# A change to a kernel

A Trainium2 kernel in raw Bass. Each change is traced through the code before it is run; then its result is given, and at the end why.

## The inputs

From the reference program:

~~~python
kernel_name = 'mk_gnn_resnorm_d2_gnn_r8_460da1'
~~~

The reference program's inputs, by name, type and shape:

~~~text
x: float32 [12500, 64]
src: int32 [400000]
dst: int32 [400000]
edge_attr_3: float32 [400000, 3]
L0_gnn_g: float32 [64, 192]
L0_gnn_mu: float32 [3, 3]
L0_gnn_sigma: float32 [3, 3]
L0_gnn_root_w: float32 [64, 64]
L0_gnn_bias: float32 [64]
L1_gnn_W_self1: float32 [64, 64]
L1_gnn_W_neigh1: float32 [64, 64]
L1_gnn_b1: float32 [64]
L1_gnn_W_self2: float32 [64, 64]
L1_gnn_W_neigh2: float32 [64, 64]
L1_gnn_b2: float32 [64]
~~~

## The kernel

This version passes the check below. Parts that the changes do not touch are left out, as marked.

~~~python
from contextlib import ExitStack
import concourse.bass as bass
from concourse import mybir
F32 = mybir.dt.float32
I32 = mybir.dt.int32
I16 = mybir.dt.int16
F16 = mybir.dt.float16
BF16 = mybir.dt.bfloat16
ALU = mybir.AluOpType
ACT = mybir.ActivationFunctionType
AX_X = mybir.AxisListType.X
P = 128
D = 64
K = 3
A = 3
TN = 125
LN_EPS = 1e-5
SIGMA_EPS = 1e-14
def gnn_kernel(nc, x, src, dst, attr, g, mu, sigma, root_w, bias, w_self1, w_neigh1, b1,
               w_self2, w_neigh2, b2, out):
    N = x.shape[0]
    E = src.shape[0]
    NT = N // TN
    NB = E // P
    CH = 125
    BC = NB // CH
    SB = 5
    NS = BC // SB
# ... lines 29 to 56 stand in the diff
        def sb(name, shape, dt=F32):
            return ctx.enter_context(nc.sbuf_tensor(name, shape, dt))
        def ps(name, shape):
            return ctx.enter_context(nc.psum_tensor(name, shape, F32))
        def sem(name):
            return ctx.enter_context(nc.semaphore(name))
        src_col = sb("src_col", [P, NB], I16)
        dst_col = sb("dst_col", [P, NB], I16)
        w_now = sb("w_now", [P, 2, K, BC])
        key_col = sb("key_col", [P, PB + PAD])
# ... lines 67 to 99 stand in the diff
        t_nat = [wide[0:CH, j * BC * P:(j + 1) * BC * P] for j in range(3)]
# ... lines 101 to 122 stand in the diff
        bias_t = sb("bias_t", [P, 3, D])
# ... lines 124 to 131 stand in the diff
        ptr = [[ps(f"ptr{s}{h}", [P, 512]) for h in range(2)] for s in range(2)]
        pout = [ps(f"pout{s}", [P, 512]) for s in range(2)]
        s_load = sem("s_load")
        s_src = sem("s_src")
        s_attr = sem("s_attr")
        s_const = sem("s_const")
        s_pre = sem("s_pre")
        s_sq = sem("s_sq")
        s_wexp = sem("s_wexp")
        s_nat = [sem(f"s_nat{f}") for f in range(7)]
        s_wdram = sem("s_wdram")
        s_first = sem("s_first")
# ... lines 144 to 158 stand in the diff
        s_wt = sem("s_wt")
        s_wp = sem("s_wp")
        s_tab = sem("s_tab")
        s_v = sem("s_v")
        s_table = sem("s_table")
        common = ("idx", "gath0", "gath1", "gfree", "local", "oh", "ohused", "added")
        sage = ("done", "a0", "a1", "afree0", "afree1", "dense", "split", "splitv")
        passes = [{k: sem(f"s{p}_{k}") for k in common + more} for p, more in enumerate((
            ("wg", "w0", "w1", "done"), sage, sage, (), ()))]
        common = ("catv", "tr", "eva", "mm", "z", "fin")
        epis = [{k: sem(f"e{p}_{k}") for k in common + more} for p, more in enumerate((
            ("x0", "x1", "evv", "keep", "finv", "fina"), ("cata",), ("cata", "finv", "fina")))]
        s_out = sem("s_out")
        s_tick = sem("s_tick")
        s_tickv = sem("s_tickv")
        block = ctx.enter_context(nc.Block())
        FIELDS = 7
        EV = [(k, min(4, BC - k)) for k in range(0, BC, 4)]
# ... lines 177 to 183 stand in the diff
                body(i * 2, 0, i)
                body(i * 2 + 1, 1, i)
                if after:
                    after()
            if n % 2:
                body(n - 1, 0, n // 2)
        def counter(eng, name):
            r = eng.alloc_register(name)
            eng.reg_mov(r, 0)
            return r
        def within(v, lo, hi, why):
            return nc.s_assert_within(v, lo, hi, skip_runtime_bounds_check_because=why)
        def number(eng, j, lo, hi):
            return eng.value_load(num_i[0:1, j:j + 1], min_val=lo, max_val=hi)
        T_N, Q2, Q3, BAD = range(4)
# ... lines 199 to 205 left out
        def epilogue_act(act, n):
            e = epis[n]
            last = 2 * D if n == 0 else 0
            def group(c, s, i):
# ... lines 210 to 226 left out
            if n != 1:
# ... lines 228 to 230 left out
                act.activation(stat[0:TN, 2, :], stat[0:TN, 1, :], ACT.Sqrt, bias=eps_t[0:TN, :],
                               scale=1.0 / D).then_inc(e["fina"], 1)
        def epilogue_dve(dve, n, link):
# ... lines 234 to 239 left out
            def group(c, s, i):
# ... lines 241 to 263 left out
            if n == 0:
                dve.wait_ge(e["keep"], NG + 2)
                nc.vector.tensor_tensor(a, a, b, ALU.add).then_inc(e["finv"], 1)
                dve.wait_ge(e["fina"], 1)
                link(nc.vector.tensor_tensor(a, b, c, ALU.add))
            else:
                link(nc.vector.tensor_tensor(a, a, b, ALU.add))
                dve.sem_inc(e["finv"], 1)
            link(nc.vector.tensor_reduce(stat[0:TN, 0, :], a, AX_X, ALU.add))
            link(nc.vector.tensor_scalar(stat[0:TN, 0, :], stat[0:TN, 0, :], 1.0 / D, None, ALU.mult))
            nc.vector.tensor_tensor(a, a, stat[0:TN, 0, :, None].broadcast_to([TN, NT, D]), ALU.subtract).then_inc(e["finv"], 1)
            dve.wait_ge(e["fina"], 2 if n == 0 else 1)
            dve.wait_ge(e["finv"], 2)
            nc.vector.tensor_reduce(stat[0:TN, 1, :], b, AX_X, ALU.add).then_inc(e["finv"], 1)
            dve.wait_ge(e["fina"], 3 if n == 0 else 2)
# ... lines 279 to 285 stand in the diff
                with sp.Fori(0, n, 1) as t:
                    for h in range(2):
                        sp.wait_ge(m[f"afree{h}"], t + 1)
# ... lines 289 to 291 left out
        def split_act(act, n):
# ... lines 293 to 296 left out
            act.sem_inc(m["split"], 1)
            for k in range(K):
                if k:
                    act.wait_ge(m["splitv"], k)
                act.copy(split[0:TN, :, k, :], feat if k == 0 else rest).then_inc(m["split"], 1)
        def split_dve(n, link):
# ... lines 303 to 309 left out
            e.wait_ge(m["split"], K + 1)
        @block.sync
        def _(sp):
            nat = lambda a: a.rearrange("(q e) -> q e", q=CH)
            sp.dma_start(dst_nat.bitcast(I32), nat(dst)).then_inc(s_load, 16)
            sp.dma_start(attr_nat.rearrange("p e a -> p (e a)"),
                         attr.rearrange("(q e) a -> q (e a)", q=CH)).then_inc(s_attr, 16)
            sp.dma_start(src_nat.bitcast(I32), nat(src)).then_inc(s_src, 16)
# ... lines 318 to 322 left out
                sp.dma_start(t[0:D, :], a).then_inc(s_wt, 16)
                sp.dma_start(t[D:P, :], b).then_inc(s_wt, 16)
            sp.wait_ge(s_evv, (len(evs) + 1) // 2)
# ... lines 326 to 335 stand in the diff
                sp.dma_start(w_now[:, s], w_dram[:, :, bass.ds(c * BC, BC)]).then_inc(passes[0][f"w{s}"], 16)
            pairs(sp, CH, load_w)
            xg = x.rearrange("(t p) d -> p t d", p=TN)
            e = epis[0]
            def load_x(c, s, i):
                sp.wait_ge(e["tr"], c + 1)
                sp.wait_ge(e["keep"], c + 1)
                sp.dma_start(cat[0:TN, s, :, 3 * D:4 * D],
                             xg[:, bass.ds(c * GT, GT), :]).then_inc(e[f"x{s}"], 16)
            pairs(sp, NG, load_x)
            sp.wait_ge(epis[0]["fin"], 1)
            sp.dma_start(table1.rearrange("(t p) d -> p t d", p=TN), acc[0:TN, :, 0:D]).then_inc(s_table, 16)
            load_counts(sp, passes[1])
            sp.wait_ge(epis[1]["fin"], 1)
            sp.dma_start(table2.rearrange("(t p) d -> p t d", p=TN), acc[0:TN, :, 2 * D:3 * D]).then_inc(s_table, 16)
            load_counts(sp, passes[2])
            sp.wait_ge(epis[2]["fin"], 1)
            sp.dma_start(out.rearrange("(t p) d -> p t d", p=TN), acc[0:TN, :, 0:D]).then_inc(s_out, 16)
            sp.wait_ge(s_out, 16)
        @block.gpsimd
        def _(pool):
            nc.gpsimd.iota(iota[:], pattern=[[1, P]], base=0, channel_multiplier=0,
                           allow_small_or_imprecise_dtypes=True).then_inc(s_const, 1)
            nc.gpsimd.iota(pidx[:], pattern=[[1, 1]], base=0, channel_multiplier=1,
                           allow_small_or_imprecise_dtypes=True).then_inc(s_const, 1)
            nc.gpsimd.iota(tile_base[:], pattern=[[TN, NT]], base=0, channel_multiplier=0,
# ... lines 362 to 368 stand in the diff
                    pool.wait_ge(m["gfree"], c + 1)
                    pool.sem_inc(s_tick, 1)
                    nc.gpsimd.tensor_copy(idx[:, s, :], src_col[:, bass.ds((c + first) * BC, BC)]).then_inc(m["idx"], 1)
                    pool.wait_ge(m["idx"], c + 1)
                    pool.sem_inc(s_tick, 1)
# ... lines 374 to 386 left out
        def _(act):
# ... lines 388 to 393 left out
            for j in range(K * A):
                if j:
                    act.wait_ge(s_sq, 2 * j)
                act.activation(sq_nat, attr_nat[:, :, j % A], ACT.Square,
                               bias=consts[0:CH, 0, j:j + 1]).then_inc(s_sq, 1)
            act.wait_ge(s_sq, 2 * K * A)
            for k in range(K):
                act.activation(w_nat[:, k, :], w_nat[:, k, :], ACT.Exp).then_inc(s_nat[4 + k], 1)
            for n, (f, k, m) in enumerate(evs):
                if n % 2:
                    evacuate(act, n, f, k, m, s_eva)
# ... lines 405 to 431 stand in the diff
                    split_act(act, n)
        @block.tensor
        def _(pe):
# ... lines 435 to 441 stand in the diff
            for n, (f, k, m) in enumerate(evs):
                if k == 0:
                    pe.wait_ge(s_nat[f], 1)
                if n >= 4:
                    pe.wait_ge(s_eva if n % 2 else s_evv, (n - 4) // 2 + 1)
                for j in range(m):
                    nq = nats[f].shape[0]
                    t = pe.transpose(banks[n % 4][:, j * nq:(j + 1) * nq],
                                     nats[f][:, (k + j) * P:(k + j + 1) * P], ident[0:nq, 0:nq])
# ... lines 451 to 465 stand in the diff
                def chunk(c, s, i):
                    many = pe.value_load(win_tab[0:1, 1, bass.ds(c + first, 1)], min_val=1, max_val=NT)
                    with pe.Fori(0, many, 1):
                        w = within(pe.snap(windows), 0, NT * CH, "windows so far")
                        if n:
                            pe.wait_ge(m[f"gath{s}"], 16 * BC * (i + 1))
                        pe.wait_ge(m["added"], within(pe.snap(adds), 0, NT * CH, "sums so far") + 1)
                        for t in range(NS):
                            if n == 0:
                                pe.wait_ge(m["wg"], c * NS + t + 1)
                            pe.wait_ge(m["oh"], w * NS + t + 1)
                            for b in range(SB):
                                moving = wgath[:, t * SB + b, :] if n == 0 else gath[:, s, t * SB + b, :]
                                mm = pe.matmul(sums[0:TN, 0:width], onehot[:, t, b, 0:TN], moving,
                                               start=(t == 0 and b == 0), stop=(t == NS - 1 and b == SB - 1))
# ... lines 481 to 507 stand in the diff
                    q3 = number(pe, Q3, 1, NT // LP + 2)
                    tiles = number(pe, T_N, 0, MOST)
                    with pe.Fori(0, q3, 1):
                        t = within(pe.snap(tile_no), 0, NT, "tiles so far")
                        with pe.If(t < tiles):
                            pe.wait_ge(m["split"], 4)
                            pe.wait_ge(m["added"], within(pe.snap(adds), 0, NT * CH, "sums so far") + 1)
                            for h in range(2):
                                pe.wait_ge(m[f"a{h}"], t * 16 + 16)
                                for q in range(HALF * h, HALF * h + HALF):
                                    mm = pe.matmul(cells[:, 0:K * D], tile_a[0:TN, q, :], split[0:TN, q, :, :],
                                                   start=(q == 0), stop=(q == SQ - 1))
                                mm.then_inc(m[f"afree{h}"], 1)
                            pe.reg_add(adds, adds, 1)
# ... lines 522 to 537 stand in the diff
                def group(c, s, i):
                    if n:
# ... lines 540 to 559 left out
        def _(dve):
            chain = [0]
            def link(ins):
                chain[0] += 1
                ins.then_inc(s_v, 1)
                dve.wait_ge(s_v, chain[0])
# ... lines 566 to 568 left out
            link(nc.vector.tensor_scalar(consts[:, 0, :], musig[:, 0, :], -1.0, None, ALU.mult))
            link(nc.vector.tensor_tensor(consts[:, 1, :], musig[:, 1, :], musig[:, 1, :], ALU.mult))
            dve.wait_ge(s_const, 3)
# ... lines 572 to 579 stand in the diff
            nc.vector.tensor_copy(src_nat, src_nat.bitcast(I32)).then_inc(s_nat[0], 1)
            d0, d1, d2 = (t[0:PC] for t in t_nat)
            whole = d1.bitcast(I16)[:, 0:BC * P]
# ... lines 583 to 596 left out
            for f in (2, 3):
                dve.sem_inc(s_nat[f], 1)
            for j in range(K * A):
                k, a = divmod(j, A)
                dve.wait_ge(s_sq, 2 * j + 1)
                if a == 0:
                    nc.vector.tensor_scalar(w_nat[:, k, :], sq_nat, consts[0:CH, 3, j:j + 1], None,
                                            ALU.mult).then_inc(s_sq, 1)
                else:
                    nc.vector.scalar_tensor_tensor(w_nat[:, k, :], sq_nat, consts[0:CH, 3, j:j + 1],
                                                   w_nat[:, k, :], ALU.mult, ALU.add).then_inc(s_sq, 1)
# ... lines 608 to 618 stand in the diff
                link(nc.vector.tensor_scalar(unused, first_dst, group_first[0:TN, j:j + 1], None, ALU.is_lt,
# ... lines 620 to 629 stand in the diff
            link(nc.vector.tensor_scalar(sq_t[0:CH], span[0:CH], 1.0 / TN, None, ALU.mult))
            link(nc.vector.tensor_copy(spi[0:CH], sq_t[0:CH]))
            link(nc.vector.tensor_copy(sq_t[0:CH], spi[0:CH]))
# ... lines 633 to 640 left out
            nc.vector.tensor_scalar(win[0:CH, 1:2], win[0:CH, 1:2], 1.0, None, ALU.add).then_inc(s_wp, 1)
            for n, (f, k, m) in enumerate(evs):
                if n % 2 == 0:
# ... lines 644 to 713 stand in the diff
                dve.sem_inc(m["gfree"], 2)
                dve.sem_inc(m["added"], 1)
                def chunk(c, s, i):
                    tile0 = dve.value_load(win_tab[0:1, 0, bass.ds(c + first, 1)], min_val=0, max_val=NT - 1)
                    many = dve.value_load(win_tab[0:1, 1, bass.ds(c + first, 1)], min_val=1, max_val=NT)
                    if n == 0:
                        dve.wait_ge(m[f"w{s}"], 16 * (i + 1))
                        dve.wait_ge(m[f"gath{s}"], 16 * BC * (i + 1))
                        for t in range(NS):
                            sl = slice(t * SB, (t + 1) * SB)
                            w = w_now[:, s, :, sl].rearrange("p k b -> p b k")
                            nc.vector.tensor_tensor(
                                wgath[:, sl, 0:K * D].rearrange("p b (k d) -> p b k d", k=K),
                                gath[:, s, sl, :][:, :, None, :].broadcast_to([P, SB, K, D]),
                                w[:, :, :, None].broadcast_to([P, SB, K, D]), ALU.mult).then_inc(m["wg"], 1)
                        dve.wait_ge(m["wg"], c * NS + NS)
                        dve.sem_inc(m["gfree"], 1)
                    with dve.Fori(0, many, 1) as w:
                        k = within(dve.snap(windows), 0, NT * CH, "windows so far")
                        tile = within(tile0 + w, 0, NT - 1, "tile0 + many <= NT")
                        nc.vector.tensor_scalar(local[:], dst_col[:, bass.ds((c + first) * BC, BC)],
                                                tile_base[:, bass.ds(tile, 1)], None,
                                                ALU.subtract).then_inc(m["local"], 1)
                        dve.wait_ge(m["local"], k + 1)
                        for t in range(NS):
                            nc.vector.tensor_tensor(
                                onehot[:, t, :, 0:TN],
                                iota[:, None, 0:TN].broadcast_to([P, SB, TN]),
                                local[:, t * SB:(t + 1) * SB, None].broadcast_to([P, SB, TN]),
                                ALU.is_equal).then_inc(m["oh"], 1)
                        dve.wait_ge(m["ohused"], k * NS + NS)
                        dve.wait_ge(m["added"], within(dve.snap(adds), 0, NT * CH, "sums so far") + 1)
                        a = acc[0:TN, bass.ds(tile, 1), lo:lo + width].rearrange("p t d -> p (t d)")
                        nc.vector.tensor_tensor(a, sums[0:TN, 0:width], a, ALU.add).then_inc(m["added"], 1)
                        dve.reg_add(windows, windows, 1)
                        dve.reg_add(adds, adds, 1)
# ... lines 750 to 756 stand in the diff
                m = passes[n]
                def dense_adds():
                    q3 = number(dve, Q3, 1, NT // LP + 2)
                    tiles = number(dve, T_N, 0, MOST)
                    with dve.Fori(0, q3, 1):
                        t = within(dve.snap(tile_no), 0, NT, "tiles so far")
                        with dve.If(t < tiles):
                            tile = within(t, 0, NT - 1, "below tiles")
                            dve.wait_ge(m["afree1"], t + 2)
                            dve.wait_ge(m["added"], within(dve.snap(adds), 0, NT * CH, "sums so far") + 1)
                            nc.vector.tensor_reduce(dense_sum[0:TN, :],
                                                    cells[0:TN, 0:K * D].rearrange("p (k d) -> p d k", k=K),
                                                    AX_X, ALU.add).then_inc(m["dense"], 1)
                            dve.wait_ge(m["dense"], t + 1)
                            a = acc[0:TN, bass.ds(tile, 1), D:2 * D].rearrange("p t d -> p (t d)")
                            nc.vector.tensor_tensor(a, a, dense_sum[0:TN, :], ALU.add).then_inc(m["added"], 1)
# ... lines 773 to 778 left out
                else:
                    split_dve(n, link)
                    link(nc.vector.memset(acc[0:TN, :, D:2 * D], 0.0))
                    for h in range(2):
                        dve.sem_inc(m[f"afree{h}"], 1)
# ... lines 784 to 802 stand in the diff
def kernel(**inputs):
    import numpy as np
# ... lines 805 to 817 left out
~~~

## The check

Each version is built for the chip and then run in the instruction-level simulator with its race detector on. The run must end, and the outputs must be finite and agree with the reference within bounds. A version can fail by a data race, a semaphore race, a deadlock, NaN or inf, wrong values, a read of memory that it has not written, or a refusal by the build. The simulator fills memory that was never written with NaN and refuses most reads of bytes that still belong to an earlier tile.

## Change 1, to the kernel above

~~~diff
--- before.py
+++ after.py
@@ -29,28 +29,30 @@
     GT = 4
     NG = NT // GT
     assert NT * TN == N and NB * P == E and CH * BC == NB and NS * SB == BC and NG * GT == NT
-    PC = 50
+    PC = 61
     PB = PC * BC
     PAD = 3
     GN = 5
     TG = TN // GN
-    PAIRS = CH // 2
     GP = 21
     NGT = TN * GP
     SQ = N // TN
     CW = SQ * GN
     KEY = 512
-    EXACT = 2048
-    SAFE = EXACT // (2 * P)
+    GB = 3
+    GI = 5
+    SLOTS = 3
     HALF = SQ // 2
-    MOST = 60
-    STORED = MOST + -(-2 * PAIRS // TG)
+    MOST = 58
+    STORED = MOST + -(-CH * GI // TG)
     LP = (CH - PC) // 2
-    assert CW <= KEY and NGT >= PAIRS * (TG * NT // PAIRS + 2) and (LP + 1) * 2 > CH - PC
+    Q2_MAX = -(-MOST * TG // (GI * CH))
+    assert CW <= KEY and NGT >= CH * GI * Q2_MAX and (LP + 1) * 2 > CH - PC and TG % GI == 0
+    assert GI * GB % SLOTS == 0
     AW = K * D + 1
     table1 = nc.dram_tensor("table_x1", [N, D], F32).ap()
     w_dram = nc.dram_tensor("edge_weights", [P, K, NB], F32).ap()
-    group_dram = nc.dram_tensor("group_table", [2, NGT], I32).ap()
+    group_dram = nc.dram_tensor("group_table", [NGT], I32).ap()
     counts = nc.dram_tensor("counts", [STORED, TN, SQ, P], F16).ap()
     table2 = nc.dram_tensor("table_h", [N, D], F32).ap()
     with ExitStack() as ctx:
@@ -67,33 +69,41 @@
         sp_col = sb("sp_col", [P, PB + PAD])
         acc = sb("acc", [P, NT, AW])
         gath = sb("gath", [P, 2, BC, D])
-        wide = sb("wide", [P, SQ * K * D // 2])
+        TILE = SQ * P // 2
+        wide = sb("wide", [P, BC * AW + 2 * TILE + 1])
+        stored = wide[:, BC * AW + 1:BC * AW + 1 + 2 * TILE].bitcast(F16) \
+            .rearrange("p (j s d) -> p j s d", j=2, s=SQ)
+        tile_a = stored[:, 1]
         wgath = wide[:, 0:BC * AW].rearrange("p (b a) -> p b a", b=BC)
         w_col = wide[:, 0:K * NB].rearrange("p (k b) -> p k b", k=K)
-        split = wide[:].bitcast(BF16).rearrange("p (s k d) -> p s k d", s=SQ, k=K)
-        tile_a = sb("tile_a", [P, SQ, P], F16)
-        cell_oh = sb("cell_oh", [P, 2, KEY], F16)
-        sp_oh = sb("sp_oh", [P, 2, P], F16)
-        iota_h = sb("iota_h", [P, KEY], F16)
-        zero_h = sb("zero_h", [P, P], F16)
-        key_base = sb("key_base", [P, 1])
+        split = wide[:, 0:SQ * K * D // 2].bitcast(BF16).rearrange("p (s k d) -> p s k d", s=SQ, k=K)
+        cell_oh = sb("cell_oh", [P, SLOTS, CW], F16)
+        small = cell_oh[:].rearrange("p n c -> p (n c)")[:, 0:2 * (5 * NT + D)].bitcast(F32)
+        stat = small[:, 0:4 * NT].rearrange("p (j t) -> p j t", j=4)
+        rcount = small[:, 4 * NT:5 * NT]
+        dense_sum = small[:, 5 * NT:5 * NT + D]
+        sp_oh = sb("sp_oh", [P, GI, GB, TN], F16)
+        iota_h = sb("iota_h", [P, CW], F16)
+        key_base = sb("key_base", [P, GI])
+        key_rel = sb("key_rel", [P, GI, GB])
+        one_col = sb("one_col", [P, 1])
         group_first = sb("group_first", [P, GP + 1])
         below = sb("below", [P, GP + 1])
-        gtab = sb("gtab", [P, 3, GP])
-        gtab_i = sb("gtab_i", [P, 2, GP], I32)
-        cell_max = sb("cell_max", [P, 2])
-        bad_col = sb("bad_col", [P, 1])
-        row = sb("row", [1, 3, P])
+        gtab = sb("gtab", [P, GP])
+        gtab_i = sb("gtab_i", [P, GP], I32)
+        bad_col = sb("bad_col", [P, 2])
         num = sb("num", [1, 8])
         num_i = sb("num_i", [1, 8], I32)
-        dense_sum = sb("dense_sum", [P, D])
         onehot = sb("onehot", [P, NS, SB, P])
+        flat_oh = onehot[:].rearrange("p n b c -> p (n b c)")
+        row = flat_oh[0:1, 0:4 * P].rearrange("o (j c) -> o j c", j=4)
+        steps = flat_oh[0:1, 4 * P:5 * P]
         idx = sb("idx", [P, 2, BC], I32)
         local = sb("local", [P, BC])
         acc_flat = acc[:].rearrange("p t a -> p (t a)")
         attr_nat = acc_flat[0:CH, 0:A * BC * P].rearrange("p (e a) -> p e a", a=A)
         w_nat = acc_flat[0:CH, A * BC * P:2 * A * BC * P].rearrange("p (k e) -> p k e", k=K)
-        ab = tile_a[:].rearrange("p s d -> p (s d)").bitcast(F32)
+        ab = wide[:, BC * AW + 1 + TILE:BC * AW + 1 + 2 * TILE]
         dst_nat = ab[0:CH, 0:BC * P]
         src_nat = ab[0:CH, BC * P:2 * BC * P]
         sq_nat = onehot[:].rearrange("p n b c -> p (n b c)")[0:CH, 0:BC * P]
@@ -101,22 +111,20 @@
         gflat = gath[:].rearrange("p s b d -> p (s b d)")
         first_dst = gflat[0:TN, 0:PB]
         unused = gflat[0:TN, BC * P // 2:BC * P // 2 + PB]
-        group_tab = acc[TN:TN + 1].rearrange("o t a -> o (t a)")[:, 0:2 * NGT].bitcast(I32) \
-            .rearrange("o (j g) -> o j g", j=2)
+        group_tab = acc[TN:TN + 1].rearrange("o t a -> o (t a)")[:, 0:NGT].bitcast(I32)
         assert 2 * A * BC * P <= NT * AW and PB <= BC * P // 2
         musig = sb("musig", [P, 2, K * A])
         consts = sb("consts", [P, 4, K * A])
         iota = sb("iota", [P, P])
         pidx = sb("pidx", [P, 1])
         ident = sb("ident", [P, P])
-        later = sb("later", [P, P])
         tile_base = sb("tile_base", [P, NT])
         span = sb("span", [P, 2])
         spi = sb("spi", [P, 2], I32)
         sq_t = sb("sq_t", [P, 2])
         fix = sb("fix", [P, 2])
         win = sb("win", [P, 2])
-        win_tab = sb("win_tab", [1, 3, P], I32)
+        win_tab = sb("win_tab", [1, 2, P], I32)
         cat = wide[:, 0:2 * GT * 2 * P].rearrange("p (s t c) -> p s t c", s=2, t=GT)
         catT = onehot[:].rearrange("p n b c -> p (n b c)")[:, 0:4 * GT * TN] \
             .rearrange("p (s h t q) -> p s h t q", s=2, h=2, t=GT)
@@ -124,8 +132,6 @@
         w0 = sb("w0", [P, 2, D])
         w1 = sb("w1", [P, D])
         w2 = sb("w2", [P, D])
-        rcount = sb("rcount", [P, NT])
-        stat = sb("stat", [P, 4, NT])
         eps_t = sb("eps_t", [P, 1])
         sums = ps("sums", [P, 512])
         cells = ps("cells", [P, 512])
@@ -144,15 +150,15 @@
         s_gdram = sem("s_gdram")
         s_gtab = sem("s_gtab")
         s_base = sem("s_base")
-        s_cready = sem("s_cready")
+        s_rel = sem("s_rel")
+        s_cell = sem("s_cell")
+        s_abs = sem("s_abs")
+        s_sp = sem("s_sp")
+        s_stored = sem("s_stored")
         s_cused = sem("s_cused")
-        s_cells = sem("s_cells")
         s_evac = sem("s_evac")
         s_aout = sem("s_aout")
-        s_cmax = sem("s_cmax")
         s_start = sem("s_start")
-        s_flag = sem("s_flag")
-        s_high = sem("s_high")
         s_tr = sem("s_tr")
         s_evv = sem("s_evv")
         s_eva = sem("s_eva")
@@ -177,7 +183,9 @@
         evs = [(f, k, m) for f in range(FIELDS) for k, m in EV]
         nats = [src_nat, dst_nat, t_nat[2][0:PC], t_nat[0][0:PC]] + [w_nat[:, k, :] for k in range(K)]
         cols = [src_col[:], dst_col[:], key_col[:, 0:PB], sp_col[:, 0:PB]] + [w_col[:, k, :] for k in range(K)]
-        firsts = [pout[0], pout[1], cells]
+        firsts = [pout[0], pout[1], cells, sums]
+        FB = 512 // PC
+        group_cells = [cells, pout[0], pout[1], ptr[0][0], ptr[0][1]]
         banks = [ptr[0][0], ptr[0][1], ptr[1][0], ptr[1][1]]
         def pairs(eng, n, body, after=None):
             with eng.Fori(0, n // 2, 1) as i:
@@ -279,7 +287,7 @@
             link(nc.vector.reciprocal(stat[0:TN, 3, :], stat[0:TN, 2, :]))
             nc.vector.tensor_tensor(a, a, stat[0:TN, 3, :, None].broadcast_to([TN, NT, D]), ALU.mult).then_inc(e["fin"], 1)
         def load_counts(sp, m):
-            sp.wait_ge(s_flag, 2)
+            sp.wait_ge(s_tab, 1)
             with sp.If(number(sp, BAD, 0, 1) < 1):
                 sp.wait_ge(m["split"], 1)
                 n = number(sp, T_N, 1, MOST)
@@ -326,10 +334,9 @@
             sp.wait_ge(s_eva, len(evs) // 2)
             sp.dma_start(w_dram, w_col).then_inc(s_wdram, 16)
             sp.wait_ge(s_gtab, 1)
-            for j in range(2):
-                sp.dma_start(group_dram[j].rearrange("(q g) -> q g", q=TN), gtab_i[0:TN, j, :]).then_inc(s_gdram, 16)
-            sp.wait_ge(s_gdram, 32)
-            sp.dma_start(group_tab, group_dram.rearrange("(o j) g -> o j g", o=1)).then_inc(s_gdram, 16)
+            sp.dma_start(group_dram.rearrange("(q g) -> q g", q=TN), gtab_i[0:TN, :]).then_inc(s_gdram, 16)
+            sp.wait_ge(s_gdram, 16)
+            sp.dma_start(group_tab, group_dram.rearrange("(o g) -> o g", o=1)).then_inc(s_gdram, 16)
             sp.wait_ge(s_wdram, 16)
             def load_w(c, s, i):
                 sp.wait_ge(passes[0]["gfree"], c + 1)
@@ -362,7 +369,7 @@
                            allow_small_or_imprecise_dtypes=True).then_inc(s_const, 1)
             nc.gpsimd.iota(group_first[0:TN, :], pattern=[[GN, GP + 1]], base=0, channel_multiplier=GN * GP,
                            allow_small_or_imprecise_dtypes=True).then_inc(s_const, 1)
-            nc.gpsimd.iota(iota_h[:], pattern=[[1, KEY]], base=0, channel_multiplier=0,
+            nc.gpsimd.iota(iota_h[:], pattern=[[1, CW]], base=0, channel_multiplier=0,
                            allow_small_or_imprecise_dtypes=True).then_inc(s_const, 1)
             def gather_chunks(m, n, first, many):
                 def gather(c, s, i):
@@ -405,27 +412,52 @@
             act.wait_ge(s_evv, (len(evs) + 1) // 2)
             act.wait_ge(s_eva, len(evs) // 2)
             act.wait_ge(s_start, 1)
-            column, tile_no, group_no = (counter(act, x) for x in ("column", "tile_no", "group_no"))
+            act.wait_ge(s_gdram, 32)
+            column, tile_no, half, group_no = (
+                counter(act, x) for x in ("column", "tile_no", "half", "group_no"))
+            first_block = [act.alloc_register(f"act_first{u}") for u in range(GI)]
             def store_groups():
-                q2 = number(act, Q2, 1, NGT // PAIRS)
+                q2 = number(act, Q2, 1, Q2_MAX)
                 with act.Fori(0, q2, 1):
-                    g = within(act.snap(group_no), 0, NGT, "as many groups as PAIRS * q2")
-                    j = within(act.snap(column), 0, TN - GN, "cleared at the end of a tile")
-                    act.wait_ge(s_cells, g + 1)
-                    act.copy(tile_a[0:TN, :, bass.ds(j, GN)],
-                             cells[0:TN, 0:CW].rearrange("p (s j) -> p s j", j=GN)).then_inc(s_evac, 1)
-                    act.reg_add(group_no, group_no, 1)
-                    act.reg_add(column, column, GN)
-                    with act.If(j >= TN - GN):
+                    g = within(act.snap(group_no), 0, NGT - GI, "GI * CH * q2 groups")
+                    j = within(act.snap(column), 0, TN - GI * GN, "cleared at the end of a tile")
+                    s = within(act.snap(half), 0, 1, "0 and 1 in turn")
+                    act.reg_load(first_block, group_tab[0:1, bass.ds(g, GI)])
+                    def source_one_hots(u):
+                        b = within(act.snap(first_block[u]), 0, PB - 1, "a block")
+                        act.wait_ge(s_cused, (g + u) * GB + GB)
+                        for i in range(GB):
+                            act.activation(sp_oh[:, u, i, :], iota_h[:, 0:TN], ACT.Abs,
+                                           bias=sp_col[:, bass.ds(b + i, 1)], scale=-1.0).then_inc(s_abs, 1)
+                        act.wait_ge(s_abs, (g + u) * GB + GB)
+                        act.activation(sp_oh[:, u], sp_oh[:, u], ACT.Relu, bias=one_col[:],
+                                       scale=-1.0).then_inc(s_sp, 1)
+                    def evacuate_cells(u):
+                        act.wait_ge(s_cused, (g + u) * GB + GB + GI * GB)
+                        act.copy(stored[0:TN, bass.ds(s, 1), :, bass.ds(j + u * GN, GN)]
+                                 .rearrange("p o s j -> p (o s) j"),
+                                 group_cells[u][0:TN, 0:CW].rearrange("p (s j) -> p s j", j=GN)).then_inc(s_evac, 1)
+                    source_one_hots(0)
+                    for u in range(1, GI):
+                        source_one_hots(u)
+                        evacuate_cells(u - 1)
+                    evacuate_cells(GI - 1)
+                    act.reg_add(group_no, group_no, GI)
+                    act.reg_add(column, column, GI * GN)
+                    with act.If(j >= TN - GI * GN):
                         t = within(act.snap(tile_no), 0, STORED - 1, "as many tiles as groups / TG")
-                        act.wait_ge(s_evac, g + 2)
+                        act.wait_ge(s_evac, g + 2 * GI)
+                        act.wait_ge(s_aout, t * 16 + 16)
                         act.dma_start(counts[bass.ds(t, 1)].rearrange("o p s d -> (o p) s d"),
-                                      tile_a[0:TN]).then_inc(s_aout, 16)
-                        act.wait_ge(s_aout, t * 16 + 16)
+                                      stored[0:TN, bass.ds(s, 1)].rearrange("p o s d -> p (o s) d")).then_inc(s_aout, 16)
                         act.reg_mov(column, 0)
                         act.reg_add(tile_no, tile_no, 1)
-            with act.Fori(0, PAIRS, 1):
+                        act.reg_mov(half, 1 - s)
+            with act.Fori(0, CH, 1):
                 store_groups()
+            act.wait_ge(s_evac, within(act.snap(group_no), 0, NGT, "groups so far") + GI)
+            act.wait_ge(s_aout, within(act.snap(tile_no), 0, STORED, "tiles so far") * 16 + 16)
+            act.sem_inc(s_stored, 1)
             for n in range(3):
                 epilogue_act(act, n)
                 if n < 2:
@@ -435,7 +467,7 @@
             pe.wait_ge(s_v, 4)
             pe.wait_ge(s_nat[1], 1)
             for k in range(BC):
-                t = pe.matmul(firsts[k // 10][0:TN, k % 10 * PC:(k % 10 + 1) * PC],
+                t = pe.matmul(firsts[k // FB][0:TN, k % FB * PC:(k % FB + 1) * PC],
                               dst_nat[0:PC, k * P:k * P + 1].broadcast_to([PC, TN]), ident[0:PC, 0:PC],
                               start=True, stop=True)
             t.then_inc(s_first, 1)
@@ -451,15 +483,16 @@
                 t.then_inc(s_tr, 1)
             pe.wait_ge(s_wp, 1)
             for o, c, r in ((sums[0:1, 0:P], win[0:CH, 0:1], ident), (sums[0:1, P:2 * P], win[0:CH, 1:2], ident),
-                            (sums[0:1, 2 * P:3 * P], win[0:CH, 1:2], later), (sums[0:1, 3 * P:4 * P], sq_t[0:CH, 1:2], ident),
+                            (sums[0:1, 2 * P:3 * P], sq_t[0:CH, 1:2], ident),
                             (cells[0:1, 0:P], span[0:CH, 0:1], ident), (cells[0:1, P:2 * P], span[0:CH, 1:2], ident),
-                            (cells[0:1, 2 * P:3 * P], bad_col[0:CH, :], ident)):
+                            (cells[0:1, 2 * P:3 * P], bad_col[0:CH, 0:1], ident),
+                            (cells[0:1, 3 * P:4 * P], bad_col[0:CH, 1:2], ident)):
                 t = pe.matmul(o[:, 0:CH], c, r[0:CH, 0:CH], start=True, stop=True)
             t.then_inc(s_wp, 1)
             pe.wait_ge(s_tab, 1)
-            windows, adds, pair_no, group_no, tile_no = (
-                counter(pe, x) for x in ("pe_windows", "pe_adds", "pe_pairs", "pe_groups", "pe_tiles"))
-            def sum_chunks(m, n, first, number_of, after=None):
+            windows, adds, group_no, tile_no = (
+                counter(pe, x) for x in ("pe_windows", "pe_adds", "pe_groups", "pe_tiles"))
+            def sum_chunks(m, n, first, number_of, after_chunk=None, after_pair=None):
                 width = AW if n == 0 else D
                 pe.reg_mov(windows, 0)
                 pe.reg_mov(adds, 0)
@@ -481,27 +514,24 @@
                             mm.then_inc(m["ohused"], 1)
                         pe.reg_add(windows, windows, 1)
                         pe.reg_add(adds, adds, 1)
-                pairs(pe, number_of, chunk, after)
-            pe.wait_ge(s_gdram, 48)
+                    if after_chunk:
+                        after_chunk()
+                pairs(pe, number_of, chunk, after_pair)
+            pe.wait_ge(s_gdram, 32)
             pe.wait_ge(s_start, 1)
             def count_groups():
-                q2 = number(pe, Q2, 1, NGT // PAIRS)
+                q2 = number(pe, Q2, 1, Q2_MAX)
                 with pe.Fori(0, q2, 1):
-                    g = within(pe.snap(group_no), 0, NGT - 1, "as many groups as PAIRS * q2")
-                    n2 = pe.value_load(group_tab[0:1, 1, bass.ds(g, 1)], min_val=1, max_val=PB)
-                    pe.wait_ge(s_evac, g + 1)
-                    pe.wait_ge(s_cready, within(pe.snap(pair_no), 0, PB + NGT, "pairs so far") * 4 + 2)
-                    pe.matmul(cells[0:TN, 0:CW], zero_h[:, 0:TN], iota_h[:, 0:CW], start=True, stop=False)
-                    with pe.Fori(0, n2, 1):
-                        k = within(pe.snap(pair_no), 0, PB + NGT, "pairs so far")
-                        for u in range(2):
-                            pe.wait_ge(s_cready, k * 4 + 2 * u + 2)
-                            pe.matmul(cells[0:TN, 0:CW], sp_oh[:, u, 0:TN], cell_oh[:, u, 0:CW],
-                                      start=False, stop=False).then_inc(s_cused, 1)
-                        pe.reg_add(pair_no, pair_no, 1)
-                    pe.matmul(cells[0:TN, 0:CW], zero_h[:, 0:TN], iota_h[:, 0:CW],
-                              start=False, stop=True).then_inc(s_cells, 1)
-                    pe.reg_add(group_no, group_no, 1)
+                    g = within(pe.snap(group_no), 0, NGT - GI, "GI * CH * q2 groups")
+                    for u in range(GI):
+                        pe.wait_ge(s_evac, g + u + 1)
+                        pe.wait_ge(s_sp, g + u + 1)
+                        for i in range(GB):
+                            n = u * GB + i
+                            pe.wait_ge(s_cell, g * GB + n + 2)
+                            pe.matmul(group_cells[u][0:TN, 0:CW], sp_oh[:, u, i, :], cell_oh[:, n % SLOTS, :],
+                                      start=(i == 0), stop=(i == GB - 1)).then_inc(s_cused, 1)
+                    pe.reg_add(group_no, group_no, GI)
             for n in range(3):
                 m = passes[n]
                 def dense_tiles():
@@ -522,16 +552,12 @@
                             pe.reg_add(tile_no, tile_no, 1)
                 if n == 0:
                     sum_chunks(m, n, 0, CH, count_groups)
-                    pe.wait_ge(m["done"], 1)
-                    pe.wait_ge(s_evac, within(pe.snap(group_no), 0, NGT, "groups so far") + 1)
-                    pe.matmul(cells[0:1, 0:TN], cell_max[0:TN, 0:1], ident[0:TN, 0:TN],
-                              start=True, stop=True).then_inc(s_high, 1)
+                    pe.wait_ge(s_stored, 1)
                 else:
-                    pe.wait_ge(s_flag, 2)
                     with pe.If(number(pe, BAD, 0, 1) > 0):
                         sum_chunks(passes[2 + n], n, 0, PC)
                     pe.reg_mov(tile_no, 0)
-                    sum_chunks(m, n, PC, CH - PC, dense_tiles)
+                    sum_chunks(m, n, PC, CH - PC, None, dense_tiles)
                 e = epis[n]
                 pe.wait_ge(s_wt, 16 * 11)
                 weights = [[w0[:, 0, :], w0[:, 1, :]], [w1[:]], [w2[:]]][n]
@@ -572,8 +598,7 @@
             nc.vector.tensor_scalar(consts[:, 2, :], consts[:, 1, :], SIGMA_EPS, -2.0, ALU.add, ALU.mult)
             nc.vector.memset(eps_t[:], LN_EPS)
             link(nc.vector.tensor_scalar(ident[:], iota[:], pidx[:, 0:1], None, ALU.is_equal))
-            nc.vector.reciprocal(consts[:, 3, :], consts[:, 2, :])
-            link(nc.vector.tensor_scalar(later[:], iota[:], pidx[:, 0:1], None, ALU.is_gt))
+            link(nc.vector.reciprocal(consts[:, 3, :], consts[:, 2, :]))
             dve.wait_ge(s_load, 16)
             nc.vector.tensor_copy(dst_nat, dst_nat.bitcast(I32)).then_inc(s_nat[1], 1)
             dve.wait_ge(s_src, 16)
@@ -608,11 +633,11 @@
             dve.wait_ge(s_sq, 2 * K * A)
             fall = sq_nat[:, 0:BC * P - 1]
             link(nc.vector.tensor_tensor(fall, dst_nat[:, 0:BC * P - 1], dst_nat[:, 1:BC * P], ALU.is_gt))
-            link(nc.vector.tensor_reduce(bad_col[0:CH], fall, AX_X, ALU.max))
+            link(nc.vector.tensor_reduce(bad_col[0:CH, 0:1], fall, AX_X, ALU.max))
             dve.wait_ge(s_first, 1)
-            for j in range(0, BC, 10):
-                c = min(10, BC - j) * PC
-                nc.vector.tensor_copy(first_dst[:, j * PC:j * PC + c], firsts[j // 10][0:TN, 0:c])
+            for j in range(0, BC, FB):
+                c = min(FB, BC - j) * PC
+                nc.vector.tensor_copy(first_dst[:, j * PC:j * PC + c], firsts[j // FB][0:TN, 0:c])
             dve.wait_ge(s_const, 5)
             link(nc.vector.memset(gtab[:], 0.0))
             for j in range(GP + 1):
@@ -620,10 +645,9 @@
                                              ALU.add, accum_out=below[0:TN, j:j + 1]))
             link(nc.vector.tensor_scalar(below[0:TN, :], below[0:TN, :], -1.0, 0.0, ALU.add, ALU.max))
             lo_b, hi_b = below[0:TN, 0:GP], below[0:TN, 1:GP + 1]
-            link(nc.vector.tensor_tensor(gtab[0:TN, 1, :], hi_b, lo_b, ALU.subtract))
-            link(nc.vector.tensor_scalar(gtab[0:TN, 1, :], gtab[0:TN, 1, :], 0.5, 1.1, ALU.mult, ALU.add))
-            link(nc.vector.tensor_copy(gtab_i[0:TN, 0, :], lo_b))
-            nc.vector.tensor_copy(gtab_i[0:TN, 1, :], gtab[0:TN, 1, :]).then_inc(s_gtab, 1)
+            link(nc.vector.tensor_tensor(gtab[0:TN, :], hi_b, lo_b, ALU.subtract))
+            link(nc.vector.tensor_reduce(bad_col[0:TN, 1:2], gtab[0:TN, :], AX_X, ALU.max))
+            nc.vector.tensor_copy(gtab_i[0:TN, :], lo_b).then_inc(s_gtab, 1)
             dve.wait_ge(s_nat[1], 1)
             nc.vector.tensor_reduce(span[0:CH, 0:1], dst_nat, AX_X, ALU.min)
             link(nc.vector.tensor_reduce(span[0:CH, 1:2], dst_nat, AX_X, ALU.max))
@@ -644,70 +668,72 @@
                     evacuate(dve, n, f, k, m, s_evv)
             dve.wait_ge(s_wp, 2)
             link(nc.vector.tensor_copy(win_tab[0:1, :, 0:CH],
-                                       sums[0:1, 0:3 * P].rearrange("o (j c) -> o j c", j=3)[:, :, 0:CH]))
+                                       sums[0:1, 0:2 * P].rearrange("o (j c) -> o j c", j=2)[:, :, 0:CH]))
             link(nc.vector.tensor_copy(row[0:1, :, 0:CH],
-                                       cells[0:1, 0:3 * P].rearrange("o (j c) -> o j c", j=3)[:, :, 0:CH]))
-            link(nc.vector.tensor_reduce(num[0:1, 4:5], sums[0:1, 3 * P:3 * P + PC], AX_X, ALU.max))
+                                       cells[0:1, 0:4 * P].rearrange("o (j c) -> o j c", j=4)[:, :, 0:CH]))
+            link(nc.vector.tensor_reduce(num[0:1, 4:5], sums[0:1, 2 * P:2 * P + PC], AX_X, ALU.max))
             link(nc.vector.tensor_scalar(num[0:1, 0:1], num[0:1, 4:5], 1.0, None, ALU.add))
             link(nc.vector.tensor_scalar(num[0:1, 7:8], num[0:1, 0:1], float(MOST), None, ALU.is_gt))
             link(nc.vector.tensor_scalar(num[0:1, 0:1], num[0:1, 0:1], float(MOST), None, ALU.min))
-            link(nc.vector.tensor_scalar(num[0:1, 1:2], num[0:1, 0:1], float(TG) / PAIRS, 1.3, ALU.mult, ALU.add))
-            link(nc.vector.tensor_scalar(num[0:1, 2:3], num[0:1, 0:1], 1.0 / LP, 1.3, ALU.mult, ALU.add))
+            for k, per in ((1, GI * CH / TG), (2, float(LP))):
+                link(nc.vector.tensor_scalar(steps[:], iota[0:1, :], per, None, ALU.mult))
+                link(nc.vector.tensor_scalar(steps[:], steps[:], num[0:1, 0:1], None, ALU.is_lt,
+                                             ALU.add, accum_out=num[0:1, k:k + 1]))
             link(nc.vector.tensor_tensor(row[0:1, 0, 0:CH - 1], row[0:1, 1, 0:CH - 1], row[0:1, 0, 1:CH], ALU.is_gt))
             link(nc.vector.tensor_reduce(num[0:1, 5:6], row[0:1, 0, 0:CH - 1], AX_X, ALU.max))
             link(nc.vector.tensor_reduce(num[0:1, 6:7], row[0:1, 2, 0:CH], AX_X, ALU.max))
             link(nc.vector.tensor_tensor(num[0:1, 3:4], num[0:1, 5:6], num[0:1, 6:7], ALU.max))
             link(nc.vector.tensor_tensor(num[0:1, 3:4], num[0:1, 3:4], num[0:1, 7:8], ALU.max))
-            link(nc.vector.tensor_copy(num_i[0:1, 0:3], num[0:1, 0:3]))
-            nc.vector.tensor_copy(num_i[0:1, 3:4], num[0:1, 3:4]).then_inc(s_tab, 1)
+            link(nc.vector.tensor_reduce(num[0:1, 5:6], row[0:1, 3, 0:TN], AX_X, ALU.max))
+            link(nc.vector.scalar_tensor_tensor(num[0:1, 3:4], num[0:1, 5:6], float(GB - 1), num[0:1, 3:4],
+                                                ALU.is_gt, ALU.max))
+            link(nc.vector.tensor_scalar(num[0:1, 6:7], num[0:1, 3:4], -1.0, 1.0, ALU.mult, ALU.add))
+            link(nc.vector.tensor_tensor(num[0:1, 0:1], num[0:1, 0:1], num[0:1, 6:7], ALU.mult))
+            nc.vector.tensor_copy(num_i[0:1, 0:4], num[0:1, 0:4]).then_inc(s_tab, 1)
             dve.wait_ge(s_tab, 1)
             dve.wait_ge(s_evv, (len(evs) + 1) // 2)
             dve.wait_ge(s_eva, len(evs) // 2)
+            dve.wait_ge(s_wdram, 16)
             nc.vector.memset(key_col[:, PB:PB + PAD], -1.0)
             nc.vector.memset(sp_col[:, PB:PB + PAD], 0.0)
-            nc.vector.memset(tile_a[:, :, TN:P], 0.0)
-            nc.vector.memset(zero_h[:], 0.0)
-            nc.vector.memset(key_base[:], 0.0)
-            link(nc.vector.memset(cell_max[:], 0.0))
+            nc.vector.memset(stored[:, 1, :, TN:P], 0.0)
+            nc.vector.memset(one_col[:], 1.0)
+            for u in range(GI):
+                nc.vector.memset(key_base[:, u:u + 1], float(u * KEY))
+            link(nc.vector.memset(stored[:, 0, :, TN:P], 0.0))
             dve.sem_inc(s_start, 1)
-            dve.sem_inc(s_evac, 1)
-            dve.sem_inc(s_cused, 2)
+            dve.sem_inc(s_evac, GI)
+            dve.sem_inc(s_cused, GI * GB)
+            dve.sem_inc(s_cell, 1)
             dve.sem_inc(s_base, 1)
-            dve.sem_inc(s_cmax, 1)
-            dve.wait_ge(s_gdram, 48)
+            dve.sem_inc(s_aout, 16)
+            dve.wait_ge(s_gdram, 32)
             dve.wait_ge(s_wdram, 16)
-            adds, windows, pair_no, group_no, tile_no, high_no = (
-                counter(dve, x) for x in ("adds", "windows", "pairs", "groups", "tiles", "high"))
+            adds, windows, group_no, bases, tile_no = (
+                counter(dve, x) for x in ("adds", "windows", "groups", "bases", "tiles"))
+            first_block = [dve.alloc_register(f"dve_first{u}") for u in range(GI)]
             def one_hots():
-                q2 = number(dve, Q2, 1, NGT // PAIRS)
-                with dve.Fori(0, q2, 1):
-                    g = within(dve.snap(group_no), 0, NGT - 1, "as many groups as PAIRS * q2")
-                    b0 = dve.value_load(group_tab[0:1, 0, bass.ds(g, 1)], min_val=0, max_val=PB - 1)
-                    n2 = dve.value_load(group_tab[0:1, 1, bass.ds(g, 1)], min_val=1, max_val=PB)
-                    with dve.Fori(0, n2, 1) as j:
-                        dve.wait_ge(s_base, g + 1)
-                        k = within(dve.snap(pair_no), 0, PB + NGT, "pairs so far")
-                        for u in range(2):
-                            b = within(b0 + j * 2 + u, 0, PB + PAD - 1, "the last block of a group, and two more")
-                            dve.wait_ge(s_cused, k * 2 + u + 1)
-                            nc.vector.tensor_scalar(sp_oh[:, u, 0:TN], iota_h[:, 0:TN], sp_col[:, bass.ds(b, 1)],
-                                                    None, ALU.is_equal).then_inc(s_cready, 1)
-                            nc.vector.tensor_scalar(cell_oh[:, u, 0:CW], iota_h[:, 0:CW], key_base[:],
-                                                    key_col[:, bass.ds(b, 1)], ALU.add, ALU.is_equal).then_inc(s_cready, 1)
-                        dve.reg_add(pair_no, pair_no, 1)
-                    with dve.If(n2 > SAFE):
-                        h = within(dve.snap(high_no), 0, NGT, "at most one to a group") * 2
-                        dve.wait_ge(s_evac, g + 2)
-                        dve.wait_ge(s_cmax, h + 1)
-                        nc.vector.tensor_reduce(cell_max[0:TN, 1:2], cells[0:TN, 0:CW], AX_X, ALU.max).then_inc(s_cmax, 1)
-                        dve.wait_ge(s_cmax, h + 2)
-                        nc.vector.tensor_tensor(cell_max[0:TN, 0:1], cell_max[0:TN, 0:1], cell_max[0:TN, 1:2],
-                                                ALU.max).then_inc(s_cmax, 1)
-                        dve.reg_add(high_no, high_no, 1)
-                    dve.wait_ge(s_cready, within(dve.snap(pair_no), 0, PB + NGT, "pairs so far") * 4)
-                    nc.vector.tensor_scalar(key_base[:], key_base[:], float(KEY), None, ALU.add).then_inc(s_base, 1)
-                    dve.reg_add(group_no, group_no, 1)
-            def add_chunks(m, n, first, number_of, after=None):
+                q2 = number(dve, Q2, 1, Q2_MAX)
+                with dve.Fori(0, q2, 1) as it:
+                    g = within(dve.snap(group_no), 0, NGT - GI, "GI * CH * q2 groups")
+                    dve.reg_load(first_block, group_tab[0:1, bass.ds(g, GI)])
+                    dve.wait_ge(s_cell, g * GB + 1)
+                    dve.wait_ge(s_base, within(dve.snap(bases), 0, NGT // GI, "times so far") + 1)
+                    for u in range(GI):
+                        b = within(dve.snap(first_block[u]), 0, PB - 1, "a block")
+                        nc.vector.tensor_scalar(key_rel[:, u, :], key_col[:, bass.ds(b, GB)], key_base[:, u:u + 1],
+                                                None, ALU.subtract).then_inc(s_rel, 1)
+                    dve.wait_ge(s_rel, g + GI)
+                    nc.vector.tensor_scalar(key_base[:], key_base[:], float(GI * KEY), None, ALU.add).then_inc(s_base, 1)
+                    for u in range(GI):
+                        for i in range(GB):
+                            n = u * GB + i
+                            dve.wait_ge(s_cused, g * GB + n + GI * GB - SLOTS + 1)
+                            nc.vector.tensor_scalar(cell_oh[:, n % SLOTS, :], iota_h[:], key_rel[:, u, i:i + 1],
+                                                    None, ALU.is_equal).then_inc(s_cell, 1)
+                    dve.reg_add(group_no, group_no, GI)
+                    dve.reg_add(bases, bases, 1)
+            def add_chunks(m, n, first, number_of, after_chunk=None, after_pair=None):
                 lo, width = (0, AW) if n == 0 else (D, D)
                 dve.reg_mov(windows, 0)
                 dve.reg_mov(adds, 0)
@@ -750,7 +776,9 @@
                     if n:
                         dve.wait_ge(m["ohused"], within(dve.snap(windows), 0, NT * CH, "windows so far") * NS)
                         dve.sem_inc(m["gfree"], 1)
-                pairs(dve, number_of, chunk, after)
+                    if after_chunk:
+                        after_chunk()
+                pairs(dve, number_of, chunk, after_pair)
                 dve.wait_ge(m["added"], within(dve.snap(adds), 0, NT * CH, "sums so far") + 1)
                 dve.sem_inc(s_tickv, 1)
             for n in range(3):
@@ -784,19 +812,10 @@
                     with dve.If(number(dve, BAD, 0, 1) > 0):
                         add_chunks(passes[2 + n], n, 0, PC)
                     dve.reg_mov(tile_no, 0)
-                    add_chunks(m, n, PC, CH - PC, dense_adds)
+                    add_chunks(m, n, PC, CH - PC, None, dense_adds)
                 dve.sem_inc(m["done"], 1)
                 if n == 0:
-                    dve.wait_ge(s_high, 1)
-                    link(nc.vector.tensor_reduce(num[0:1, 5:6], cells[0:1, 0:TN], AX_X, ALU.max))
-                    link(nc.vector.scalar_tensor_tensor(num[0:1, 3:4], num[0:1, 5:6], float(EXACT), num[0:1, 3:4],
-                                                        ALU.is_gt, ALU.max))
-                    link(nc.vector.tensor_scalar(num[0:1, 6:7], num[0:1, 3:4], -1.0, 1.0, ALU.mult, ALU.add))
-                    link(nc.vector.tensor_tensor(num[0:1, 0:1], num[0:1, 0:1], num[0:1, 6:7], ALU.mult))
-                    nc.vector.tensor_copy(num_i[0:1, 0:1], num[0:1, 0:1]).then_inc(s_flag, 1)
-                    dve.wait_ge(s_flag, 1)
-                    link(nc.vector.tensor_copy(num_i[0:1, 3:4], num[0:1, 3:4]))
-                    dve.sem_inc(s_flag, 1)
+                    dve.wait_ge(s_stored, 1)
                 epilogue_dve(dve, n, link)
 _INS = ["x", "src", "dst", "edge_attr_3", "L0_gnn_g", "L0_gnn_mu", "L0_gnn_sigma", "L0_gnn_root_w", "L0_gnn_bias",
         "L1_gnn_W_self1", "L1_gnn_W_neigh1", "L1_gnn_b1", "L1_gnn_W_self2", "L1_gnn_W_neigh2", "L1_gnn_b2"]
~~~

### Trace

1. Hunks in order.
- Constants: PC 50→61, GB=3, GI=5, SLOTS=3, MOST 58, Q2_MAX; `group_dram` becomes [NGT].
- Buffers: `tile_a` becomes half 1 of `stored` inside `wide`; `stat`, `rcount`, `dense_sum` move into `cell_oh`; `row`, `steps` into `onehot`; `ab` into `wide`; `later` and `zero_h` go.
- Semaphores: s_rel, s_cell, s_abs, s_sp, s_stored come; s_cready, s_cells, s_cmax, s_flag, s_high go.
- PSUM: `firsts` gains `sums`; `group_cells` uses five banks.
- SP: `load_counts` waits s_tab; one group-table round trip (s_gdram 32).
- ACT: builds source one-hots, evacuates, stores by halves.
- PE: fixed GI×GB matmuls per trip of the Q2 loop after each chunk; waits s_stored.
- DVE: BAD computed before s_tab; new `one_hots`; s_stored wait.

2. Shapes. Old `tile_a` held dst and src, so SQ*64 ≥ 256*BC; CW ≤ 512 gives SQ ≤ 102; the fourth entry of `firsts` with FB=8 suggests BC > 24. With SB=5 and GT=4 this fits BC=25, SQ=NT=100, N=12500, NB=3125 (inferred). Then PB=1525, CW=500, TILE=6400, NS=5, Q2_MAX=ceil(1450/625)=3, STORED=83. The asserts hold: 2625 ≥ 1875, 66 > 64, 1525 ≤ 1600, 15%3=0.

3. Does SBUF still fit? Bytes per partition: src/dst_col 12500, w_now 600, key/sp_col 12224, acc 77200, gath 12800, wide 17626*4=70504, cell_oh 3000, sp_oh 3750, iota_h 1000, onehot 12800, idx+local 300, iota+ident 1024, tile_base 400, bias_t 768, w0..w2 1024, win_tab 1024, small ones about 770. Sum about 211690. The Trainium skill gives about 208 KiB usable, 212992. Rounding every tensor to 32 bytes adds about 540, giving about 212230. It fits narrowly.

4. Overlaps in `wide`. `wgath` is words 0..4825, `stored[0]` 4826..11226, `stored[1]` 11226..17626. `split` is 0..9600: does it meet `tile_a`? 9600 < 11226, so no. `t_nat` (0..9600) and `w_col` (0..9375) miss `ab` (11226..17626, exactly 6400 words for dst and src). `stored[0]` lies over `w_col`, which a DMA reads to `w_dram`; the new `dve.wait_ge(s_wdram, 16)` precedes the memset. `stored[1]` lies over dst/src, last read by transposes; the s_evv and s_eva waits cover them.

5. `cell_oh` as `small`: 2*(500+64)=1128 of 1500 fp16 elements. Could the epilogue write `stat` or `rcount` while PE still reads `cell_oh`? DVE waits s_stored first; ACT increments it after `s_evac` counts every group, and each evacuation waited on that group's last matmul. Ordered. The epilogue lines that write `rcount` are left out. `row`/`steps` occupy `onehot` row 0 only after the linked `fall` reduction; DVE alone uses them before the chunk one-hots overwrite them.

6. PSUM setup. `firsts[k // FB]`: k=0..7, 8..15, 16..23, 24; slices end at 8*61=488 ≤ 512. DVE copies them before it releases s_wp, so the later matmuls into `sums` and `cells` follow. The rows written are 3 in `sums`, 4 in `cells`, and the readers use `2 * P`, `4 * P` and `2 * P:2 * P + PC`: matched. `bad_col[0:TN, 1:2]` is written and linked before s_wp; TN=CH=125. Successive `start` matmuls in one bank clear bits, not data.

7. Numbers. About 61*3200 edges cover 48.8 tiles if dst is spread evenly, T_N=49. Q2 counts j with 25j < 49: 2, giving 1250 groups = 50 tiles. Q3 counts 32j < 49: 2, giving 64 tries. At T_N=58: 3 and 2. These cover. BAD covers unsorted dst, T_N over MOST, and a span above 2 blocks; T_N is zeroed after Q2 and Q3 are taken. `num_i` is final before s_tab, so dropping s_flag in `load_counts` loses nothing. Counts stay at or below 384, exact in fp16, so the old EXACT test is not needed.

8. Values. Base of group g+u is (g+u)*512: initial u*512 plus 2560 per trip. `key_rel` is an exact fp32 difference; neighbouring groups fall at -512..-13 or 512 up, outside 0..499. Last block b=1524, slice to 1527 inside 1528; pad keys -1 never match. `Relu(1-|sp-i|)` gives exactly 0 or 1 for integers. If a group spans at most 3 blocks, all its edges are seen.

9. Semaphores, first trip g=0. s_cused=15, s_evac=5, s_cell=1, s_base=1. DVE writes five `key_rel` rows, waits s_rel 5, bumps `key_base`; slots n=0,1,2 wait s_cused 13,14,15 and go; n=3 waits 16, matmul 0. PE n=0 waits s_evac 1, s_sp 1, s_cell 2. ACT group 0 waits s_cused 3, then s_abs 3, Relu, s_sp. Evacuation 0 waits 18=15+3. No cycle.

10. Middle trip g=625. DVE waits s_cell 1876 = 1+1875, so `key_rel` is no longer read; s_base 126. ACT u=0 reuses `sp_oh[0]` at s_cused 1878 = 15+621*3: group 620 done. PE u=0 waits s_evac 626 = 5+621: group 620 evacuated. DVE n=0 waits 1888 = 15+1873: matmul 1872, the slot's former user, done. Last trip g=1245 follows the same formulas; its final evacuations give s_evac 1255, the value ACT waits for with group_no 1250.

11. Does store halving race? At j=100, g=20: s_evac wait 30 = 5+25. s_aout wait 16 is met by DVE's increment; DMA 0 issues from half 0; half becomes 1. At t=1, wait 32 proves DMA 0 landed before DMA 1 issues, and tile 2 reuses half 0 only after that. One DMA is in flight at a time, so the full-count rule of the Trainium skill's DMA page holds. The end waits 50*16+16. That page also says a DMA semaphore must be 0 at first DMA use; here DVE adds 16 first. The wait at 16 orders that increment before the first DMA, so no wait can be met by mixed counts; a build check on it is not shown.

12. Cross-engine cadence. PE and DVE both call the count work after each chunk (DVE's pass 0 call is left out). PE dropped the wait on `done`; does a reader of `wgath` remain? The last count group follows the last chunk's matmuls in PE order, so s_stored covers them, and the five count banks are evacuated before the epilogue reuses them.

13. Legality. Activations take [P,1] fp32 bias, fp16 output in SBUF; matmul 125×500 fits a bank; no GpSimd PSUM access. `reg_load` into five registers and `1 - s` on a snapped value are the unfamiliar forms; nothing printed rules them out. `group_tab` readers on ACT and DVE both wait s_gdram 32.

14. Weighing: no printed line breaks. Riskiest access is the evacuation into a half of `stored` that a DMA may still read, closed by `act.wait_ge(s_aout, t * 16 + 16)`. Remaining risks are the tight SBUF sum and the pre-incremented s_aout. The forecast is a pass.

Verdict before the run: it passes the check (chance of passing: 73 in 100).

### Result

The version passed the check.

## Why change 1 passed

A near version failed with a data race:

~~~text
RaceCondition: Single-core race (core 0)
WRITE(wide) without proper synchronization with prior op READ(wide) that updates s_wdram to 16, but this WRITE only waited on s_wdram >= 0. The prior op is SDMA packets on HWDGE queue of SP (qSPDynamicHW) engines 0,1,2,3,4,5,6,7,8,9,10,11,12,13,14,15 (#11 on engine 0).
Prior Instruction I-65 :  SP DMACopy wait:S[s_eva]>=24 out=[dt.float32@edge_weights_set:[[9375, 128], [1, 9375]]] in=[dt.float32@wide_set:[[17626, 128], [1, 9375]]] queue=qSPDynamicHW mode=Copy oob_is_err=True cce_op=AluOpType.bypass single_packet=False ant_dge_precooked=True  update:S[s_wdram]+=16
[cut]
~~~

From that version to this one:

~~~diff
--- before.py
+++ after.py
@@ -439,5 +439,4 @@
                                  group_cells[u][0:TN, 0:CW].rearrange("p (s j) -> p s j", j=GN)).then_inc(s_evac, 1)
                     source_one_hots(0)
-                    act.wait_ge(s_aout, within(act.snap(tile_no), 0, STORED - 1, "tiles begun") * 16 + 16)
                     for u in range(1, GI):
                         source_one_hots(u)
@@ -449,4 +448,5 @@
                         t = within(act.snap(tile_no), 0, STORED - 1, "as many tiles as groups / TG")
                         act.wait_ge(s_evac, g + 2 * GI)
+                        act.wait_ge(s_aout, t * 16 + 16)
                         act.dma_start(counts[bass.ds(t, 1)].rearrange("o p s d -> (o p) s d"),
                                       stored[0:TN, bass.ds(s, 1)].rearrange("p o s d -> p (o s) d")).then_inc(s_aout, 16)
@@ -457,5 +457,5 @@
                 store_groups()
             act.wait_ge(s_evac, within(act.snap(group_no), 0, NGT, "groups so far") + GI)
-            act.wait_ge(s_aout, within(act.snap(tile_no), 0, STORED, "tiles so far") * 16 + 32)
+            act.wait_ge(s_aout, within(act.snap(tile_no), 0, STORED, "tiles so far") * 16 + 16)
             act.sem_inc(s_stored, 1)
             for n in range(3):
@@ -694,4 +694,5 @@
             dve.wait_ge(s_evv, (len(evs) + 1) // 2)
             dve.wait_ge(s_eva, len(evs) // 2)
+            dve.wait_ge(s_wdram, 16)
             nc.vector.memset(key_col[:, PB:PB + PAD], -1.0)
             nc.vector.memset(sp_col[:, PB:PB + PAD], 0.0)
@@ -706,5 +707,5 @@
             dve.sem_inc(s_cell, 1)
             dve.sem_inc(s_base, 1)
-            dve.sem_inc(s_aout, 32)
+            dve.sem_inc(s_aout, 16)
             dve.wait_ge(s_gdram, 32)
             dve.wait_ge(s_wdram, 16)
~~~

The easiest place to break is the new overlap inside `wide`. `w_col` is its first 9375 words, as the message's input pattern shows. `stored` half 0 starts at word 4826, because `BC * AW` is 25 × 193 = 4825 and one word is skipped. SP's copy `sp.dma_start(w_dram, w_col)` reads that range once s_eva reaches 24. DVE passes the same s_evv and s_eva waits and then runs `link(nc.vector.memset(stored[:, 0, :, TN:P], 0.0))`. Those waits show that `w_col` was filled; none shows that the DMA has finished reading it.

`dve.wait_ge(s_wdram, 16)`, placed before the memsets, supplies that order. The near version lacked it, and the message reports a WRITE(wide) that "only waited on s_wdram >= 0" against this very DMA. The writing instruction is cut off, but the half 0 memset is DVE's only write into that range between the place of the new wait and the older one. The s_aout lines of the diff do not order anything against this DMA. Half 1 starts at word 11226, beyond the read. The older `dve.wait_ge(s_wdram, 16)` stands after the memsets, too late for them.

The rule comes from the message, and the DMA page agrees that the full count means the transfer is done. Before the change the padding memset went to a separate `tile_a`, outside `wide`, so it needed no such wait.

The trace in hindsight. The forecast was right. Step 4 decided it: it set `stored[0]` over `w_col` and named the new s_wdram wait before the memset, which is the line the near version lacked. Step 14 ranked another access as riskiest, the evacuation guarded by s_aout; that guard is sound, but it is not the one this message concerns.

The inferred sizes of step 2 are borne out by 9375 = 3 × 3125 and 17626 in the message. Steps 5 and 12 rested partly on left-out lines, and the 32-byte rounding in step 3 was a guess. The pass settles that the build accepts the SBUF sum, the unfamiliar register forms of step 13 and the DVE increment of s_aout before its first DMA. It does not settle the last on a chip: not run.

To carry over. When a buffer is moved into storage shared with another view, list every DMA that still reads the old view and check that the first write through the new one, a padding memset included, waits for that DMA's full completion count. A wait that the data was produced does not cover this.
